# A change to a kernel

A Trainium2 kernel in raw Bass. Each change is traced through the code before it is run; then its result is given, and at the end why.

## The inputs

The reference program's inputs, by name, type and shape:

~~~text
x: float32 [2048, 512]
adj: float32 [2048, 2048]
L0_gnn_rel_pair_index: int32 [10000, 2]
L0_gnn_Wq: float32 [512, 512]
L0_gnn_bq: float32 [512]
L0_gnn_Wk: float32 [512, 512]
L0_gnn_bk: float32 [512]
L1_gnn_W_seq: float32 [512, 512]
L1_gnn_a1: float32 [32]
L1_gnn_a2: float32 [32]
L1_gnn_W_out: float32 [512, 512]
L1_gnn_b_out: float32 [512]
~~~

## The kernel

This version passes the check below. Parts that the changes do not touch are left out, as marked.

~~~python
from contextlib import ExitStack
import concourse.bass as bass
from concourse import mybir
F32 = mybir.dt.float32
BF16 = mybir.dt.bfloat16
I32 = mybir.dt.int32
U32 = mybir.dt.uint32
U8 = mybir.dt.uint8
F8 = mybir.dt.float8e4
ALU = mybir.AluOpType
ACT = mybir.ActivationFunctionType
AX = mybir.AxisListType
P = 128
N = 2048
D = 512
NT = N // P
KT = D // P
EPS = 1e-5
NREL = 1500
ET = -(-NREL // P)
NE = ET * P
E = 10000
EP = 125
EC = E // EP
PLANES = 3
HA = 8
DK = D // HA
CH = NE // 512
BIG = float(2.0 ** 100)
DIAG = 1e-7
HB = 16
DH = D // HB
DZ = DH + 1
GH = 2
NG = HB // GH
SLOPE = 0.2
SHIFT = 40.0
NEAR = 2.0
SIGNS = 0x80808080
# ... lines 40 to 42 left out
        def _(pool):
            pool.memset(t["ident"][:, :], 0.0).then_inc(s["zeroed"], 1)
            pool.memset(t["identb"][:, :], 0.0).then_inc(s["zeroed"], 1)
            pool.memset(t["offdiag"][:, :], 1.0).then_inc(s["zeroed"], 1)
            pool.wait_ge(s["zeroed"], 3)
            for m, fill in ((t["offdiag"], 0.0), (t["ident"], 1.0), (t["identb"], 1.0)):
                pool.affine_select(out=m[:, :], in_=m[:, :], compare_op=ALU.not_equal, fill=fill, base=0,
                                   pattern=[[-1, P]], channel_multiplier=1).then_inc(s["const"], 1)
        @block.vector
        def _(dve):
            dve.wait_ge(s["const"], 1)
            dve.tensor_copy(t["offdiag8"][:, :], t["offdiag"][:, :], saturate=False).then_inc(s["lasting"], 1)
ADJ_RING = 4
REL = 0x38
class At:
    def __init__(self, pair, n):
        self.pair, self.n = pair, n
    def at(self, off=0):
        return 2 * self.pair + (self.n + off)
    def half(self, off=0):
        return self.pair + (self.n + off) // 2
    def par(self, off=0):
        return (self.n + off) % 2
    def rows(self, off=0):
        return bass.ds(self.at(off) * P, P)
class FirstLayer:
    def __init__(self, nc, c):
        sb = lambda name, shape, dt=F32: c.enter_context(nc.sbuf_tensor(f"f_{name}", shape, dt))
        sem = lambda name: c.enter_context(nc.semaphore(f"f_{name}"))
# ... lines 72 to 78 left out
        self.adj_in = [sem(f"adj_in{i}") for i in range(ADJ_RING)]
        self.joined, self.cleared, self.marked, self.nbr_ready, self.low_ready, self.big_set = (
            sem("joined"), sem("cleared"), sem("marked"), sem("nbr"), sem("low"), sem("big_set"))
    def load_related(self, sp, t, it):
        for i in range(PLANES):
            sp.dma_start(self.rel[it % 2][:, i, :], t["rel_planes"][i][it * P:(it + 1) * P, :]).then_inc(self.rel_in[it % 2], 16)
    def load_adj(self, pool, io, it):
        r = it % ADJ_RING
        pool.dma_start(self.adjn[:, r, :], io["adj"][it * P:(it + 1) * P, :]).then_inc(self.adj_in[r], 16)
    def clear_diagonal(self, dve, t, it):
        own = self.adjn[:, it % ADJ_RING, it * P:(it + 1) * P].bitcast(U32)
        dve.wait_ge(self.adj_in[it % ADJ_RING], 16 * (it // ADJ_RING + 1))
        last = dve.tensor_tensor(own, own, t["offdiag8"][:, :].bitcast(U32), ALU.bitwise_and)
        last.then_inc(self.cleared if it < ET else self.nbr_ready, 1)
    def join_planes(self, dve, it):
        rel = self.rel[it % 2]
        dve.wait_ge(self.rel_in[it % 2], 16 * PLANES * (it // 2 + 1))
        for i in range(1, PLANES):
            if i > 1:
                dve.wait_ge(self.joined, (PLANES - 1) * it + i - 1)
            dve.tensor_tensor(rel[:, 0, :].bitcast(U32), rel[:, 0, :].bitcast(U32), rel[:, i, :].bitcast(U32),
                              ALU.bitwise_or).then_inc(self.joined, 1)
    def mark_related(self, dve, it):
# ... lines 102 to 106 left out
        dve.tensor_tensor(self.scored[:, :].bitcast(U32), self.rel[it % 2][:, 0, :].bitcast(U32), near,
                          ALU.bitwise_and).then_inc(self.marked, 1)
        dve.wait_ge(self.marked, it + 1)
        dve.tensor_tensor(near, near, self.scored[:, :].bitcast(U32), ALU.bitwise_xor).then_inc(self.nbr_ready, 1)
    def make_low(self, act, it):
        act.wait_ge(self.marked, it + 1)
        act.activation(self.low[it % 2][:, :], self.scored[:, :], ACT.Identity, bias=self.minus_big[:, 0:1],
                       scale=BIG).then_inc(self.low_ready, 1)
def stage1(nc, c, io, t, s, ps, f):
    sb = lambda name, shape, dt=F32: c.enter_context(nc.sbuf_tensor(name, shape, dt))
    sem = lambda name: c.enter_context(nc.semaphore(name))
# ... lines 118 to 132 left out
    CX = 4
    x_in = [sem(f"s1_x_in{i}") for i in range(NT // CX)]
    w_in = [sem(f"s1_w_in{i}") for i in range(2)]
    bias_in, rel_in = sem("s1_bias_in"), sem("s1_rel_in")
# ... lines 137 to 143 left out
    Q, K = 0, 1
    turns = [("w", K, k) for k in range(KT)] + [("h", 0, i) for i in range(ET)] + [("w", Q, k) for k in range(KT)]
    groups = [(w, dt, ch) for w, ch in ((K, 0), (K, 1), (K, 2), (Q, 0), (Q, 1), (Q, 2)) for dt in range(KT)]
    G = len(groups)
    plane_of = [e % PLANES for e in range(EC)]
    with nc.Block() as block:
        @block.sync
        def _(sp):
            def load_x(i):
                sp.dma_start(h[:, CX * i:CX * (i + 1), :], io["x"][CX * P * i:CX * P * (i + 1), :]
                             .rearrange("(t p) k -> p t k", p=P)).then_inc(x_in[i], 16)
            def load_w(i, name):
                sp.dma_start(wnat[i][:, :, :], io[name].rearrange("(t p) k -> p t k", p=P)).then_inc(w_in[i], 16)
            load_x(0)
            load_w(K, "L0_gnn_Wk")
            load_x(1)
            load_x(2)
            for i in range(PLANES):
                sp.wait_ge(plane_zero[i], 16)
            load_w(Q, "L0_gnn_Wq")
            load_x(3)
            for i in range(PLANES):
                sp.wait_ge(related[i], 16 * plane_of.count(i))
            for it in range(2):
                f.load_related(sp, t, it)
        @block.gpsimd
        def _(pool):
            pool.dma_start(rel[0:EP, :, :], io["L0_gnn_rel_pair_index"].rearrange("(p c) s -> p c s", p=EP)).then_inc(rel_in, 16)
            pool.memset(zero[:, :], 0).then_inc(zero_set, 1)
            pool.memset(ones[:, :], REL).then_inc(zero_set, 1)
            pool.memset(f.minus_big[:, :], -BIG).then_inc(f.big_set, 1)
            for i, b in enumerate((io["L0_gnn_bq"], io["L0_gnn_bk"])):
                pool.dma_start(bias[:, i, :], b.rearrange("(t p) -> p t", p=P),
                               allow_slow_non_contiguous=True).then_inc(bias_in, 16)
            pool.wait_ge(zero_set, 2)
            pool.wait_ge(x_in[0], 16)
            for i in range(PLANES):
                pool.dma_start(t["rel_planes"][i].rearrange("(t p) j -> p t j", p=P),
                               zero[:, None, :].bitcast(U8).to_broadcast([P, ET, NE])).then_inc(plane_zero[i], 16)
            for it in range(ADJ_RING):
                f.load_adj(pool, io, it)
            pool.wait_ge(flat_ready, 1)
            for e, plane in enumerate(plane_of):
                n = plane_of[:e].count(plane)
                if n:
                    pool.wait_ge(related[plane], 16 * n)
                else:
                    pool.wait_ge(plane_zero[plane], 16)
                pool.indirect_dma_start(t["rel_planes"][plane].rearrange("i (j o) -> (i j) o", o=1),
                                        bass.IndirectOffsetOnAxis(ap=flat[0:EP, e:e + 1], axis=0),
                                        ones[0:EP, 0:1], None).then_inc(related[plane], 16)
        @block.vector
        def _(dve):
            dve.wait_ge(rel_in, 16)
            dve.scalar_tensor_tensor(flat[0:EP, :], rel[0:EP, :, 0], float(NE), rel[0:EP, :, 1], ALU.mult,
                                     ALU.add).then_inc(flat_ready, 1)
            def norm(i):
                js = slice(CX * i, CX * (i + 1))
                dve.wait_ge(x_in[i], 16)
                for j in range(CX * i, CX * (i + 1)):
                    dve.bn_stats(stats[:, j, :], h[:, j, :]).then_inc(stat, 1)
                dve.wait_ge(stat, 2 * CX * i + CX)
                for j in range(CX * i, CX * (i + 1)):
                    dve.bn_aggr(mv[:, j, :], stats[:, j, :]).then_inc(stat, 1)
                dve.wait_ge(stat, 2 * CX * (i + 1))
                dve.tensor_scalar(rstd[:, js], mv[:, js, 1], EPS, None, ALU.add).then_inc(var_ready, 1)
                dve.wait_ge(std_ready, i + 1)
                dve.reciprocal(rstd[:, js], std[:, js]).then_inc(rstd_ready, 1)
                dve.wait_ge(rstd_ready, i + 1)
                dve.scalar_tensor_tensor(nmr[:, js], mv[:, js, 0], -1.0, rstd[:, js], ALU.mult, ALU.mult).then_inc(norm_ready, 1)
            def copy(lo, hi):
                for n in range(lo, hi):
                    kind, w, k = turns[n]
                    dve.wait_ge(turned, n + 1)
                    if kind == "w":
                        dve.tensor_copy(wT[w][:, k, :], ps[:, n % 4, :]).then_inc(copied, 1)
                    else:
                        dve.tensor_copy(hT[:, :, k * P:(k + 1) * P],
                                        ps[:, n % 4, :].rearrange("p (k i) -> p k i", k=KT)).then_inc(copied, 1)
            norm(0)
            copy(0, 8)
            dve.wait_ge(bias_in, 32)
            dve.tensor_scalar(bias8[:, :], bias[:, 0, :], DK ** -0.5, None, ALU.mult).then_inc(bias_ready, 1)
            norm(1)
            norm(2)
            copy(8, 16)
            norm(3)
            copy(16, 20)
            for it in range(2):
                f.clear_diagonal(dve, t, it)
                f.join_planes(dve, it)
                f.mark_related(dve, it)
        @block.scalar
        def _(act):
            def norm(i):
                js = slice(CX * i, CX * (i + 1))
                act.wait_ge(var_ready, i + 1)
                act.activation(std[:, js], rstd[:, js], ACT.Sqrt).then_inc(std_ready, 1)
                act.wait_ge(norm_ready, i + 1)
                for j in range(CX * i, CX * (i + 1)):
                    act.activation(h[:, j, :], h[:, j, :], ACT.Relu, bias=nmr[:, j:j + 1],
                                   scale=rstd[:, j:j + 1]).then_inc(h_ready, 1)
            def biased(lo, hi):
                for g in range(lo, hi):
                    w, dt, ch = groups[g]
                    act.wait_ge(proj, g + 1)
                    act.activation(f.qk[:, w, dt, ch * 512:(ch + 1) * 512], ps[:, 4 + g % 4, :], ACT.Identity,
                                   bias=bias8[:, dt:dt + 1] if w == Q else bias[:, 1, dt:dt + 1],
                                   scale=DK ** -0.5 if w == Q else 1.0).then_inc(biased_out, 1)
            for i in range(3):
                norm(i)
            act.wait_ge(bias_ready, 1)
            biased(0, 8)
            norm(3)
            biased(8, G)
            act.wait_ge(f.big_set, 1)
            for it in range(2):
                f.make_low(act, it)
        @block.tensor
        def _(pe):
            def turn(lo, hi):
                for n in range(lo, hi):
                    kind, w, k = turns[n]
                    if kind == "w":
                        pe.wait_ge(w_in[w], 16)
                    else:
                        pe.wait_ge(h_ready, k + 1)
                    if n >= 4:
                        pe.wait_ge(copied, n - 3)
                    for b in range(4):
                        src = wnat[w][:, b, k * P:(k + 1) * P] if kind == "w" else h[:, k, b * P:(b + 1) * P]
                        last = pe.transpose(ps[:, n % 4, b * P:(b + 1) * P], src, t["ident"][:, :])
                    last.then_inc(turned, 1)
            def project(lo, hi, needs):
                pe.wait_ge(copied, needs)
                for g in range(lo, hi):
                    w, dt, ch = groups[g]
                    if g >= 4:
                        pe.wait_ge(biased_out, g - 3)
                    for k in range(KT):
                        last = pe.matmul(ps[:, 4 + g % 4, :], wT[w][:, k, dt * P:(dt + 1) * P],
                                         hT[:, k, ch * 512:(ch + 1) * 512], start=(k == 0), stop=(k == KT - 1))
                    last.then_inc(proj, 1)
            pe.wait_ge(s["const"], 3)
            turn(0, 8)
            project(0, 4, 8)
            turn(8, 12)
            project(4, 8, 12)
            turn(12, 16)
            project(8, 12, 16)
            turn(16, 20)
            project(12, G, 20)
def stage2(nc, c, io, t, s, ps, f):
    sb = lambda name, shape, dt=F32: c.enter_context(nc.sbuf_tensor(name, shape, dt))
    sem = lambda name: c.enter_context(nc.semaphore(name))
    h = t["h"]
    Q, K = 0, 1
    qk, adjn, low = f.qk, f.adjn, f.low
    ex = sb("s2_exp", [P, HA, NE])
    W = [sb(f"s2_W{i}", [P, N]) for i in range(2)]
    WT = [sb(f"s2_WT{i}", [P, 2, P]) for i in range(2)]
    xt = [sb(f"s2_x{i}", [P, D]) for i in range(2)]
    negm = sb("s2_negm", [P, 2, HA])
    negd = sb("s2_negd", [P, HA])
    zs = sb("s2_zs", [P, 2, HA])
    n0 = sb("s2_n0", [P, 2])
    e0 = sb("s2_e0", [P, 3, HA])
    e1 = sb("s2_e1", [P, 3, HA])
    z = sb("s2_z", [P, HA])
    rz = sb("s2_rz", [P, HA])
    r8 = sb("s2_r8", [P, HA])
    re = sb("s2_re", [P, 2, HA])
    cd = sb("s2_cd", [P, 2])
    diag = sb("s2_diag", [P, 1])
    stats = sb("s2_stats", [P, 6])
    x_in = [sem(f"s2_x_in{i}") for i in range(2)]
    y_out = [sem(f"s2_y_out{i}") for i in range(2)]
    consts, consts_e = sem("s2_consts"), sem("s2_consts_e")
    scores, masked, exped, rowsum, efac = sem("s2_scores"), sem("s2_masked"), sem("s2_exped"), sem("s2_rowsum"), sem("s2_efac")
    fac, w_started, diag_added, added, w_ready = (sem("s2_fac"), sem("s2_w_started"), sem("s2_diag_added"), sem("s2_added"),
                                                  sem("s2_w_ready"))
    turned, turned_out, agg, summed = sem("s2_turned"), sem("s2_turned_out"), sem("s2_agg"), sem("s2_summed")
    measured, kept = sem("s2_measured"), sem("s2_kept")
    PAIRS = HA // 2
    with nc.Block() as block:
        @block.sync
        def _(sp):
            for n in range(NT):
                b = n % 2
                if n + 2 < ET:
                    sp.wait_ge(f.marked, n + 1)
                    f.load_related(sp, t, n + 2)
                if n >= 2:
                    sp.wait_ge(y_out[b], 16 * (n // 2))
                    sp.wait_ge(measured, n - 1)
                sp.dma_start(xt[b][:, :], io["x"][n * P:(n + 1) * P, :]).then_inc(x_in[b], 16)
                if n:
                    sp.wait_ge(summed, n)
                    sp.dma_start(t["x1"][(n - 1) * P:n * P, :], xt[1 - b][:, :]).then_inc(y_out[1 - b], 16)
            sp.wait_ge(summed, NT)
            sp.dma_start(t["x1"][(NT - 1) * P:, :], xt[1][:, :]).then_inc(y_out[1], 16)
            for i in range(2):
                sp.wait_ge(y_out[i], 16 * (NT // 2))
        @block.gpsimd
        def _(pool):
            pool.memset(negd[:, :], -DIAG).then_inc(consts, 1)
            pool.memset(diag[:, :], DIAG).then_inc(consts, 1)
            for n in range(ADJ_RING, NT):
                pool.wait_ge(w_started, n - ADJ_RING + 1)
                f.load_adj(pool, io, n)
        @block.tensor
        def _(pe):
            def score(n, p):
                if n or p:
                    pe.wait_ge(masked, HA * n + 2 * p)
                for ch in range(CH):
                    for half in range(2):
                        rows = slice(half * DK, (half + 1) * DK)
                        last = pe.matmul(ps[:, 3 * half + ch, :], qk[rows, Q, p, n * P:(n + 1) * P],
                                         qk[rows, K, p, ch * 512:(ch + 1) * 512], start=True, stop=True)
                        if ch == CH - 1:
                            last.then_inc(scores, 1)
            def turn(n, m):
                if m == 0:
                    pe.wait_ge(w_ready, n + 1)
                if n or m:
                    pe.wait_ge(turned_out, HA * n + m)
                for b in range(2):
                    last = pe.transpose(ps[:, 6, b * P:(b + 1) * P],
                                        W[n % 2][:, (2 * m + b) * P:(2 * m + b + 1) * P], t["ident"][:, :])
                last.then_inc(turned, 1)
            def aggregate(n, m):
                if m == 0 and n:
                    pe.wait_ge(summed, n)
                pe.wait_ge(turned_out, HA * n + m + 1)
                for b in range(2):
                    last = pe.matmul(ps[:, 7, :], WT[m % 2][:, b, :], h[:, 2 * m + b, :],
                                     start=(m == 0 and b == 0), stop=(m == HA - 1 and b == 1))
                last.then_inc(agg, 1)
            def step(n):
                for p in range(PAIRS):
                    if n + 1 < ET:
                        score(n + 1, p)
                    if n > 0:
                        for m in (2 * p, 2 * p + 1):
                            turn(n - 1, m)
                            if m:
                                aggregate(n - 1, m - 1)
                if n > 0:
                    aggregate(n - 1, HA - 1)
            for n in range(-1, NT + 1):
                step(n)
        @block.scalar
        def _(act):
            act.wait_ge(consts, 2)
            act.activation(e0[:, 2, :], negd[:, :], ACT.Exp).then_inc(consts_e, 1)
            act.activation(e1[:, 2, :], negd[:, :], ACT.Exp, bias=diag[:, 0:1]).then_inc(consts_e, 1)
            def start_w(n):
                act.wait_ge(fac, 6 * (n + 1))
                if n >= 2:
                    act.wait_ge(turned, HA * (n - 1))
                act.activation(W[n % 2][:, :], adjn[:, n % ADJ_RING, :], ACT.Copy, scale=cd[:, 0:1]).then_inc(w_started, 1)
            def count(n):
                act.wait_ge(f.nbr_ready, n + 1)
                if n >= 2:
                    act.wait_ge(fac, 6 * (n - 1))
                act.activation(adjn[:, n % ADJ_RING, :], adjn[:, n % ADJ_RING, :], ACT.Copy, saturate=False,
                               accum_out=n0[:, n % 2:n % 2 + 1]).then_inc(rowsum, 1)
            def exp(n, hd):
                b = n % 2
                act.wait_ge(masked, HA * n + hd + 1)
                act.activation(ex[:, hd, :], ex[:, hd, :], ACT.Exp, bias=negm[:, b, hd:hd + 1], scale=-1.0,
                               accum_out=zs[:, b, hd:hd + 1]).then_inc(exped, 1)
            def turned_copy(n, m):
                act.wait_ge(turned, HA * n + m + 1)
                if n or m >= 2:
                    act.wait_ge(agg, HA * n + m - 1)
                act.activation(WT[m % 2][:, :, :], ps[:, 6, 0:2 * P].rearrange("p (b i) -> p b i", b=2),
                               ACT.Copy).then_inc(turned_out, 1)
            def step(n):
                b = (n + 1) % 2
                if 0 <= n < NT:
                    start_w(n)
                if n + 1 < NT:
                    count(n + 1)
                for hd in range(HA):
                    if hd == 4 and 2 <= n + 2 < ET and n >= 0:
                        f.make_low(act, n + 2)
                    if n > 0:
                        turned_copy(n - 1, hd)
                    if n + 1 < ET:
                        exp(n + 1, hd)
                if n + 1 < ET:
                    act.activation(e0[:, b, :], negm[:, b, :], ACT.Exp).then_inc(efac, 1)
                    act.activation(e1[:, b, :], negm[:, b, :], ACT.Exp, bias=diag[:, 0:1]).then_inc(efac, 1)
            for n in range(-1, NT + 1):
                step(n)
        @block.vector
        def _(dve):
            dve.wait_ge(consts_e, 2)
            def finish(n):
                dve.wait_ge(agg, HA * (n + 1))
                dve.wait_ge(x_in[n % 2], 16 * (n // 2 + 1))
                dve.tensor_tensor(xt[n % 2][:, :], xt[n % 2][:, :], ps[:, 7, :], ALU.add).then_inc(summed, 1)
            def measure(n):
                dve.wait_ge(summed, n + 1)
                if n:
                    dve.wait_ge(kept, n)
                dve.bn_stats(stats[:, :], xt[n % 2][:, :]).then_inc(measured, 1)
                dve.wait_ge(measured, n + 1)
                dve.tensor_copy(t["stats"][:, n, :], stats[:, :]).then_inc(kept, 1)
            def factors(n):
                b, links, related = n % 2, 6 * n, n < ET
                k = b if related else 2
                dve.wait_ge(rowsum, n + 1)
                if n:
                    dve.wait_ge(w_started, n)
                if related:
                    dve.wait_ge(exped, HA * (n + 1))
                    dve.wait_ge(efac, 2 * (n + 1))
                    dve.scalar_tensor_tensor(z[:, :], e0[:, k, :], n0[:, b:b + 1], zs[:, b, :], ALU.mult,
                                             ALU.add).then_inc(fac, 1)
                    dve.wait_ge(fac, links + 1)
                    dve.tensor_tensor(z[:, :], z[:, :], e1[:, k, :], ALU.add).then_inc(fac, 1)
                else:
                    dve.scalar_tensor_tensor(z[:, :], e0[:, k, :], n0[:, b:b + 1], e1[:, k, :], ALU.mult,
                                             ALU.add).then_inc(fac, 2)
                dve.wait_ge(fac, links + 2)
                dve.reciprocal(rz[:, :], z[:, :]).then_inc(fac, 1)
                dve.wait_ge(fac, links + 3)
                dve.tensor_scalar(r8[:, :], rz[:, :], 1.0 / HA, None, ALU.mult).then_inc(fac, 1)
                dve.scalar_tensor_tensor(re[:, 0, :], rz[:, :], 1.0 / HA, e0[:, k, :], ALU.mult, ALU.mult,
                                         accum_out=cd[:, 0:1]).then_inc(fac, 1)
                dve.scalar_tensor_tensor(re[:, 1, :], rz[:, :], 1.0 / HA, e1[:, k, :], ALU.mult, ALU.mult,
                                         accum_out=cd[:, 1:2]).then_inc(fac, 1)
            def add_diagonal(n):
                own = W[n % 2][:, n * P:(n + 1) * P]
                dve.wait_ge(fac, 6 * (n + 1))
                dve.wait_ge(w_started, n + 1)
                dve.scalar_tensor_tensor(own, t["ident"][:, :], cd[:, 1:2], own, ALU.mult, ALU.add
                                         ).then_inc(diag_added if n < ET else w_ready, 1)
            def add_head(n, hd):
                dve.wait_ge(*((added, (HA - 1) * n + hd) if hd else (diag_added, n + 1)))
                dve.scalar_tensor_tensor(W[n % 2][:, 0:NE], ex[:, hd, :], r8[:, hd:hd + 1], W[n % 2][:, 0:NE], ALU.mult,
                                         ALU.add).then_inc(added if hd < HA - 1 else w_ready, 1)
            def mask(n, hd):
                dve.wait_ge(scores, HA * n + hd + 1)
                dve.wait_ge(f.low_ready, n + 1)
                if n:
                    dve.wait_ge(*((added, (HA - 1) * (n - 1) + hd + 1) if hd < HA - 1 else (w_ready, n)))
                dve.tensor_tensor_reduce(ex[:, hd, :], ps[:, 3 * (hd % 2):3 * (hd % 2) + 3, :].rearrange("p c j -> p (c j)"),
                                         low[n % 2][:, :], -1.0, -DIAG, ALU.add, ALU.min,
                                         accum_out=negm[:, n % 2, hd:hd + 1]).then_inc(masked, 1)
            def step(n):
                if n >= 2:
                    finish(n - 2)
                    measure(n - 2)
                if 0 <= n < NT:
                    if n + 2 < ET:
                        f.join_planes(dve, n + 2)
                    factors(n)
                    if n + 2 < NT:
                        f.clear_diagonal(dve, t, n + 2)
                    if n + 2 < ET:
                        f.mark_related(dve, n + 2)
                    add_diagonal(n)
                for p in range(PAIRS):
                    for hd in (2 * p, 2 * p + 1):
                        if 0 <= n < ET:
                            add_head(n, hd)
                    for hd in (2 * p, 2 * p + 1):
                        if n + 1 < ET:
                            mask(n + 1, hd)
            for n in range(-1, NT + 1):
                step(n)
            finish(NT - 1)
            measure(NT - 1)
def stage3(nc, c, io, t, s, ps):
    sb = lambda name, shape, dt=F32: c.enter_context(nc.sbuf_tensor(name, shape, dt))
    sem = lambda name: c.enter_context(nc.semaphore(name))
    seq, adjT, nadjT = t["seq"], t["adjT"], t["nadjT"]
    xs = sb("s3_x", [P, NT, D])
    wseq = sb("s3_w", [P, KT, D])
    mv = sb("s3_mv", [P, NT, 2])
    std = sb("s3_std", [P, NT])
    rstd = sb("s3_rstd", [P, NT])
    nmr = sb("s3_nmr", [P, NT])
    hb = [sb(f"s3_h{i}", [P, D]) for i in range(2)]
    hT = [sb(f"s3_hT{i}", [P, KT, P]) for i in range(2)]
    a12 = sb("s3_a", [P, 2, DH])
    prod = [sb(f"s3_prod{i}", [P, 2, D]) for i in range(2)]
    adjb = [sb(f"s3_adj{i}", [P, N], BF16) for i in range(2)]
    sc = sb("s3_sc", [P, 2, HB, NT])
    top = sb("s3_top", [P, HB])
    topa = sb("s3_topa", [P, HB])
    d = sb("s3_d", [P, HB, NT])
    u = sb("s3_u", [P, HB, NT])
    m = sb("s3_m", [P, HB, NT])
    wexp = sb("s3_wexp", [P, 2, HB, NT])
    shift = sb("s3_shift", [P, 1])
    s1T = sb("s3_s1T", [P, 2, P])
    chunks = ((0, 2), (2, 4), (4, 8), (8, 12), (12, NT))
    x_in = [sem(f"s3_x_in{i}") for i in range(len(chunks))]
    w_in, a_in = sem("s3_w_in"), sem("s3_a_in")
    adj_in = [sem(f"s3_adj_in{i}") for i in range(2)]
    consts, stat, var_ready, std_ready, norm_ready = (sem("s3_consts"), sem("s3_stat"), sem("s3_var"), sem("s3_std"),
                                                      sem("s3_norm"))
    h_ready, h_turned, hT_ready, adj_turned, adj_out_a, adj_out_v, seq_psum, seq_ready, prods, scored = (
        sem("s3_h"), sem("s3_h_turned"), sem("s3_hT"), sem("s3_adj_turned"), sem("s3_adj_out_a"), sem("s3_adj_out_v"),
        sem("s3_seq_psum"), sem("s3_seq"), sem("s3_prods"), sem("s3_scored"))
    topped, top_all, chain, expd, sT_psum, sT_ready, rows_out = (sem("s3_topped"), sem("s3_top_all"), sem("s3_chain"),
                                                                sem("s3_expd"), sem("s3_sT_psum"), sem("s3_sT"),
                                                                sem("s3_rows_out"))
    def steps(eng, step):
        for it in (0, 1):
            step(At(0, it), True)
        with eng.Fori(0, (NT - 2) // 2) as pair:
            for n in (2, 3):
                step(At(pair, n), False)
    with nc.Block() as block:
        @block.sync
        def _(sp):
            for i, (lo, hi) in enumerate(chunks):
                if i == 1:
                    sp.wait_ge(w_in, 16)
                sp.dma_start(xs[:, lo:hi, :], t["x1"][lo * P:hi * P, :].rearrange("(t p) k -> p t k", p=P)).then_inc(x_in[i], 16)
                if i == 0:
                    sp.dma_start(wseq[:, :, :], io["L1_gnn_W_seq"].rearrange("(t p) n -> p t n", p=P)).then_inc(w_in, 16)
                    for k, a in enumerate((io["L1_gnn_a1"], io["L1_gnn_a2"])):
                        sp.dma_start(a12[:, k, :], a.rearrange("(o d) -> o d", o=1).to_broadcast([P, DH])).then_inc(a_in, 16)
            sp.wait_ge(sT_ready, 2)
            for g in range(2):
                sp.dma_start(t["s1_rows"].rearrange("h (t i) -> (h t) i", i=P)[g * P:(g + 1) * P, :],
                             s1T[:, g, :]).then_inc(rows_out, 16)
            sp.wait_ge(rows_out, 32)
        @block.gpsimd
        def _(pool):
            pool.memset(shift[:, :], SHIFT).then_inc(consts, 1)
            for i in range(2):
                pool.wait_ge(*((x_in[0], 16), (w_in, 16))[i])
                pool.dma_start(adjb[i][:, :], io["adj"][i * P:(i + 1) * P, :]).then_inc(adj_in[i], 16)
            def load_adj(it):
                pool.wait_ge(adj_turned, 2 * it.at(-1))
                pool.dma_start(adjb[it.par()][:, :], io["adj"][it.rows(), :]).then_inc(adj_in[it.par()], 16)
            def products(it, first=False):
                b = it.par()
                pool.wait_ge(seq_ready, it.at(1))
                if not first:
                    pool.wait_ge(scored, 2 * it.at(-1))
                for i in range(2):
                    pool.tensor_tensor(prod[b][:, i, :].rearrange("p (h d) -> p h d", h=HB),
                                       seq[:, it.at(), :].rearrange("p (h d) -> p h d", h=HB),
                                       a12[:, i, None, :].to_broadcast([P, HB, DH]), ALU.mult).then_inc(prods, 1)
            pool.wait_ge(a_in, 32)
            for it in (0, 1):
                load_adj(At(0, it + 2))
                products(At(0, it), True)
            with pool.Fori(0, (NT - 4) // 2) as pair:
                for n in (2, 3):
                    load_adj(At(pair, n + 2))
                    products(At(pair, n))
            for it in (NT - 2, NT - 1):
                products(At(0, it))
            pool.wait_ge(topped, 1)
            pool.partition_all_reduce(topa[:, :], top[:, :], P, bass.bass_isa.ReduceOp.max).then_inc(top_all, 1)
        @block.vector
        def _(dve):
            for i in range(NT):
                dve.bn_aggr(mv[:, i, :], t["stats"][:, i, :]).then_inc(stat, 1)
            dve.wait_ge(stat, NT)
            dve.tensor_scalar(rstd[:, :], mv[:, :, 1], EPS, None, ALU.add).then_inc(var_ready, 1)
            dve.wait_ge(std_ready, 1)
            dve.reciprocal(rstd[:, :], std[:, :]).then_inc(var_ready, 1)
            dve.wait_ge(var_ready, 2)
            dve.scalar_tensor_tensor(nmr[:, :], mv[:, :, 0], -1.0, rstd[:, :], ALU.mult, ALU.mult).then_inc(norm_ready, 1)
            def turned_h(it, first=False):
                b = it.par()
                dve.wait_ge(h_turned, it.at(1))
                if not first:
                    dve.wait_ge(seq_psum, it.at(-1))
                dve.tensor_copy(hT[b][:, :, :], ps[:, b, :].rearrange("p (k i) -> p k i", k=KT)).then_inc(hT_ready, 1)
# ... lines 625 to 653 left out
            def link(ins):
                steps_done[0] += 1
                ins.then_inc(chain, 1)
                dve.wait_ge(chain, steps_done[0])
# ... lines 658 to 673 left out
        def _(act):
            act.wait_ge(var_ready, 1)
            act.activation(std[:, :], rstd[:, :], ACT.Sqrt).then_inc(std_ready, 1)
            act.wait_ge(norm_ready, 1)
            def relu(it, first):
                if not first:
                    act.wait_ge(h_turned, it.at(-1))
                act.activation(hb[it.par()][:, :], xs[:, it.at(), :], ACT.Relu, bias=nmr[:, bass.ds(it.at(), 1)],
                               scale=rstd[:, bass.ds(it.at(), 1)]).then_inc(h_ready, 1)
            def turned_adj(it):
                act.wait_ge(adj_turned, 2 * it.at() + 1)
                act.activation(adjT[:, 0:8, it.rows()], ps[:, 2, :].bitcast(BF16).rearrange("p (j i) -> p j i", j=8),
                               ACT.Copy, scale=NEAR, saturate=False).then_inc(adj_out_a, 1)
            def projected(it):
                act.wait_ge(seq_psum, it.at(1))
                act.activation(seq[:, it.at(), :], ps[:, 4 + it.par(), :], ACT.Copy).then_inc(seq_ready, 1)
            act.wait_ge(x_in[0], 16)
            relu(At(0, 0), True)
            relu(At(0, 1), True)
            for i, (lo, hi) in list(enumerate(chunks))[1:]:
                act.wait_ge(x_in[i], 16)
                for n in range(lo - 2, hi - 2):
                    relu(At(0, n + 2), False)
                    projected(At(0, n))
                    turned_adj(At(0, n))
            for it in (NT - 2, NT - 1):
                projected(At(0, it))
                turned_adj(At(0, it))
            act.wait_ge(consts, 1)
            act.wait_ge(chain, 1)
            for k, scale in ((0, 1.0), (1, SLOPE)):
                act.activation(t["e"][:, k, :, :].rearrange("p t h -> p h t"), d[:, :, :], ACT.Exp, bias=shift[:, 0:1],
                               scale=scale).then_inc(expd, 1)
            act.wait_ge(chain, 5)
            for k in range(2):
                act.activation(t["w"][:, :, :, k], wexp[:, k, :, :], ACT.Exp).then_inc(expd, 1)
        @block.tensor
        def _(pe):
            def turn(it, first):
                b = it.par()
                pe.wait_ge(h_ready, it.at(1))
                if not first:
                    pe.wait_ge(hT_ready, it.at(-1))
                for k in range(KT):
                    last = pe.transpose(ps[:, b, k * P:(k + 1) * P], hb[b][:, k * P:(k + 1) * P], t["ident"][:, :])
                last.then_inc(h_turned, 1)
            def step(it, first, last_tile=False):
                b = it.par()
                if not last_tile:
                    turn(At(it.pair, it.n + 1), first and b == 0)
                if first and b == 0:
                    pe.wait_ge(w_in, 16)
                pe.wait_ge(hT_ready, it.at(1))
                if not first:
                    pe.wait_ge(seq_ready, it.at(-1))
                for k in range(KT):
                    last = pe.matmul(ps[:, 4 + b, :], hT[b][:, k, :], wseq[:, k, :], start=(k == 0), stop=(k == KT - 1))
                last.then_inc(seq_psum, 1)
                pe.wait_ge(adj_in[b], 16 * (it.half() + 1))
                for half, out in ((0, adj_out_a), (1, adj_out_v)):
                    if not (first and b == 0):
                        pe.wait_ge(out, it.at())
                    for j in range(8):
                        last = pe.transpose(ps[:, 2 + half, :].bitcast(BF16)[:, j * P:(j + 1) * P],
                                            adjb[b][:, (8 * half + j) * P:(8 * half + j + 1) * P], t["identb"][:, :])
                    last.then_inc(adj_turned, 1)
            turn(At(0, 0), True)
            step(At(0, 0), True)
            step(At(0, 1), True)
            with pe.Fori(0, (NT - 4) // 2) as pair:
                for n in (2, 3):
                    step(At(pair, n), False)
            step(At(0, NT - 2), False)
            step(At(0, NT - 1), False, last_tile=True)
            pe.wait_ge(scored, 2 * NT)
            for g in range(2):
                if g:
                    pe.wait_ge(sT_ready, g)
                pe.transpose(ps[:, 6, g * P:(g + 1) * P],
                             sc[:, 0, 8 * g:8 * g + 8, :].rearrange("p h t -> p (h t)"), t["ident"][:, :]).then_inc(sT_psum, 1)
HALF = N // 2
HT = HALF // P
VECTOR_SIGN = (3, 8, 13)
FAR = (1, 4, 6, 9, 11, 14)
NS = NT - len(VECTOR_SIGN)
LAG = 4
CZ = 2 * DZ
def stage4(nc, c, io, t, s, ps):
    sb = lambda name, shape, dt=F32: c.enter_context(nc.sbuf_tensor(f"s4_{name}", shape, dt))
    sem = lambda name: c.enter_context(nc.semaphore(f"s4_{name}"))
    seq, adjT, nadjT = t["seq"], t["adjT"], t["nadjT"]
    V = sb("V", [P, 2, NT, 3, CZ], BF16)
# ... lines 766 to 776 left out
    psum_done, bank_free = ([sem(f"{n}{i}") for i in range(2)] for n in ("psum_done", "bank_free"))
    summed, scaled, joined, inverse, normed = sem("summed"), sem("scaled"), sem("joined"), sem("inverse"), sem("normed")
    with nc.Block() as block:
        @block.sync
        def _(sp):
            def load(n, b):
                sp.dma_start(s1b[b][:, :], t["s1_rows"][n:n + 1, :].to_broadcast([P, N])).then_inc(s1_in[b], 16)
            load(0, 0)
            load(1, 1)
            for n in range(HB - 2):
                sp.wait_ge(mask_ready, NT * (n + 1))
                load(n + 2, n % 2)
        @block.scalar
        def _(act):
            def part(m, b, p):
                act.wait_ge(*((value, 2 * (m + 1)) if p == 0 else (rest, m + 1)))
                if p == 0 and m >= 2:
                    act.wait_ge(psum_done[1], m - 1)
                act.activation(V[:, b, :, p, :], tmp[:, :, :], ACT.Copy).then_inc(hi_out if p == 0 else mid_out, 1)
            def head(n, b):
                act.wait_ge(s1_in[b], 8 * (n - b) + 16)
                for j in range(NT):
                    if j not in VECTOR_SIGN:
                        if j < NT - 1:
                            act.wait_ge(mask_used, (NT - 1) * n + j + 1)
                        elif n > 0:
                            act.wait_ge(psum_done[1], n)
                        act.activation(masks[:, j, :], s1b[b][:, :], ACT.Relu, bias=t["s2"][:, n, 0, j:j + 1], scale=BIG,
                                       saturate=False).then_inc(signs, 1)
                    if j in (5, 11) and n < HB - 1:
                        part(n + 1, 1 - b, 0 if j == 5 else 1)
            part(0, 0, 0)
            part(0, 0, 1)
            for n in range(HB):
                head(n, n % 2)
        @block.vector
        def _(dve):
# ... lines 814 to 824 left out
            def take_off(m, b, p):
                dve.wait_ge(hi_out if p == 0 else mid_out, m + 1)
                out = tmp[:, :, :] if p == 0 else V[:, b, :, 2, :]
                dve.tensor_tensor(out, tmp[:, :, :], V[:, b, :, p, :], ALU.subtract).then_inc(rest if p == 0 else split, 1)
# ... lines 829 to 833 left out
            def mask(n, j):
                if j in VECTOR_SIGN:
                    dve.wait_ge(vector_signs, len(VECTOR_SIGN) * n + VECTOR_SIGN.index(j) + 1)
                else:
                    dve.wait_ge(signs, NS * n + sum(x not in VECTOR_SIGN for x in range(j)) + 1)
                dve.tensor_tensor(masks[:, j, :].bitcast(U32), masks[:, j, :].bitcast(U32), adjT[:, j, :].bitcast(U32),
                                  ALU.bitwise_and).then_inc(mask_ready, 1)
# ... lines 841 to 844 left out
            def sum_parts(n, half):
                dve.wait_ge(psum_done[half], n + 1)
                if n > 0:
                    dve.wait_ge(scaled, n)
                    dve.wait_ge(joined, n)
                dve.reduce_sum(sums[:, half * HT:(half + 1) * HT, :, :].rearrange("p t k d -> p t (k d)"),
                               ps[:, 4 * half:4 * half + 4, :].rearrange("p b (u c) -> p (b u) c", u=2)[:, :, 0:3 * CZ]
                               .rearrange("p t (s c) -> p t c s", s=3), AX.X).then_inc(summed, 1)
                dve.wait_ge(summed, 2 * n + half + 1)
                dve.sem_inc(bank_free[half], 1)
            def scale(n):
                dve.wait_ge(summed, 2 * n + 2)
                dve.tensor_tensor(sums[:, :, :, :], sums[:, :, :, :],
                                  t["w"][:, n, :, :, None].to_broadcast([P, NT, 2, DZ]), ALU.mult).then_inc(scaled, 1)
# ... lines 859 to 863 left out
            def invert(n):
                dve.wait_ge(joined, n + 1)
                dve.reciprocal(rz[:, :], hid[:, :, DH]).then_inc(inverse, 1)
# ... lines 867 to 910 left out
        def _(pe):
            pe.sem_inc(mask_used, NT - 1)
            def step(n, b, half, j):
                base = 4 * half
                if j == 0:
                    pe.wait_ge(bank_free[half], n + 1)
                pe.wait_ge(mask_ready, NT * n + j + 1)
                if j in FAR:
                    pe.wait_ge(far_ready, len(FAR) * n + FAR.index(j) + 1)
                for i in range(HT):
                    cols = slice(half * HALF + i * P, half * HALF + (i + 1) * P)
                    out = ps[:, base + i // 2, 256 * (i % 2):256 * (i % 2) + 3 * CZ].rearrange("p (s c) -> p s c", s=3)
                    first = dict(start=(j == 0 and i % 2 == 0), stop=False, skip_group_check=True)
                    then = dict(start=False, stop=(j == NT - 1), skip_group_check=True)
                    if j in FAR:
                        pe.matmul(out[:, :, 0:DZ], masks[:, j, cols], V[:, b, j, :, 0:DZ], **first)
                        last = pe.matmul(out[:, :, DZ:CZ], fars[:, FAR.index(j), cols], V[:, b, j, :, DZ:CZ], **then)
                    else:
                        pe.matmul(out, masks[:, j, cols], V[:, b, j, :, :], **first)
                        last = pe.matmul(out[:, :, DZ:CZ], nadjT[:, j, cols], V[:, b, j, :, DZ:CZ], **then)
                if j == NT - 1:
                    last.then_inc(psum_done[half], 1)
                if half and j < NT - 1:
                    last.then_inc(mask_used, 1)
            def head(n, b):
                pe.wait_ge(split, n + 1)
                for j in range(NT):
                    step(n, b, 0, j)
                    if j >= LAG:
                        step(n, b, 1, j - LAG)
                for j in range(NT - LAG, NT):
                    step(n, b, 1, j)
            for n in range(HB):
                head(n, n % 2)
def stage5(nc, c, io, out, t, s, ps):
    sb = lambda name, shape, dt=F32: c.enter_context(nc.sbuf_tensor(name, shape, dt))
    sem = lambda name: c.enter_context(nc.semaphore(name))
    wout = sb("s5_w", [P, KT, D])
    bout = sb("s5_b", [P, D])
    hid = t["seq"]
    x1 = sb("s5_x", [P, NT, D])
    hT = [sb(f"s5_hT{i}", [P, KT, P]) for i in range(2)]
    v = [sb(f"s5_v{i}", [P, D]) for i in range(2)]
    e = [sb(f"s5_e{i}", [P, D]) for i in range(2)]
    w_in = sem("s5_w_in")
    chunks = ((0, 2), (2, 4), (4, 8), (8, 12), (12, NT))
    x_in = [sem(f"s5_x_in{i}") for i in range(len(chunks))]
    y_out = sem("s5_y_out")
    turned, turned_out, proj, biased, low, expd, added, done = (
        sem("s5_turned"), sem("s5_turned_out"), sem("s5_proj"), sem("s5_biased"),
        sem("s5_low"), sem("s5_expd"), sem("s5_added"), sem("s5_done"))
    with nc.Block() as block:
        @block.sync
        def _(sp):
            for i, (lo, hi) in enumerate(chunks):
                ts, rows = slice(lo, hi), slice(P * lo, P * hi)
                if i == 1:
                    sp.wait_ge(w_in, 32)
                if i == 0:
                    sp.dma_start(wout[:, :, :], io["L1_gnn_W_out"].rearrange("(t p) n -> p t n", p=P)).then_inc(w_in, 16)
                    sp.dma_start(bout[:, :], io["L1_gnn_b_out"].rearrange("(o d) -> o d", o=1).to_broadcast([P, D])
                                 ).then_inc(w_in, 16)
                sp.dma_start(x1[:, ts, :], t["x1"][rows, :].rearrange("(t p) d -> p t d", p=P)).then_inc(x_in[i], 16)
        @block.vector
        def _(dve):
            def begin(it, first):
                b = it.par()
                if not first:
                    dve.wait_ge(done, it.at(-1))
                dve.wait_ge(proj, it.at(1))
                dve.tensor_tensor(v[b][:, :], ps[:, 2 + b, :], bout[:, :], ALU.add).then_inc(biased, 1)
                dve.wait_ge(biased, it.at(1))
                if not first:
                    dve.wait_ge(added, it.at(-1))
                dve.tensor_scalar(e[b][:, :], v[b][:, :], 0.0, None, ALU.min).then_inc(low, 1)
            def finish(it):
                b = it.par()
                dve.wait_ge(expd, it.at(1))
                dve.scalar_tensor_tensor(e[b][:, :], e[b][:, :], -1.0, x1[:, it.at(), :], ALU.add, ALU.add).then_inc(added, 1)
                dve.wait_ge(added, it.at(1))
                dve.scalar_tensor_tensor(x1[:, it.at(), :], v[b][:, :], 0.0, e[b][:, :], ALU.max, ALU.add).then_inc(done, 1)
            dve.wait_ge(w_in, 32)
            dve.wait_ge(x_in[0], 16)
            for n in (0, 1):
                begin(At(0, n), True)
            finish(At(0, 0))
            dve.wait_ge(x_in[1], 16)
            for i, (lo, hi) in list(enumerate(chunks))[2:]:
                dve.wait_ge(x_in[i], 16)
                with dve.Fori(lo // 2 - 1, hi // 2 - 1) as pair:
                    for n in (0, 1):
                        begin(At(pair, n), False)
                        finish(At(pair, n - 1))
            for it in (NT - 2, NT - 1):
                begin(At(0, it), False)
                finish(At(0, it - 1))
            finish(At(0, NT - 1))
        @block.tensor
        def _(pe):
            def turn(it, first):
                b = it.par()
                if not first:
                    pe.wait_ge(turned_out, it.at(-1))
                for k in range(KT):
                    last = pe.transpose(ps[:, b, k * P:(k + 1) * P], hid[:, it.at(), k * P:(k + 1) * P], t["ident"][:, :])
                last.then_inc(turned, 1)
            def project(it, first):
                b = it.par()
                pe.wait_ge(turned_out, it.at(1))
                if not first:
                    pe.wait_ge(biased, it.at(-1))
                for k in range(KT):
                    last = pe.matmul(ps[:, 2 + b, :], hT[b][:, k, :], wout[:, k, :], start=(k == 0), stop=(k == KT - 1))
                last.then_inc(proj, 1)
            turn(At(0, 0), True)
            turn(At(0, 1), True)
            pe.wait_ge(w_in, 32)
            project(At(0, 0), True)
            turn(At(0, 2), False)
            project(At(0, 1), True)
            turn(At(0, 3), False)
            for n in range(2, NT - 2):
                project(At(0, n), False)
                turn(At(0, n + 2), False)
            for it in (NT - 2, NT - 1):
                project(At(0, it), False)
        @block.scalar
        def _(act):
            def copy(it, first):
                b = it.par()
                act.wait_ge(turned, it.at(1))
                if not first:
                    act.wait_ge(proj, it.at(-1))
                act.activation(hT[b][:, :, :], ps[:, b, :].rearrange("p (k i) -> p k i", k=KT), ACT.Copy).then_inc(turned_out, 1)
            def exp(it):
                b = it.par()
                act.wait_ge(low, it.at(1))
                act.activation(e[b][:, :], e[b][:, :], ACT.Exp).then_inc(expd, 1)
            copy(At(0, 0), True)
            copy(At(0, 1), True)
            with act.Fori(0, (NT - 2) // 2) as pair:
                for n in (0, 1):
                    exp(At(pair, n))
                    copy(At(pair, n + 2), False)
            for it in (NT - 2, NT - 1):
                exp(At(0, it))
        @block.gpsimd
        def _(pool):
            with pool.Fori(0, NT // 2) as pair:
                for n in (0, 1):
                    it = At(pair, n)
                    pool.wait_ge(done, it.at(1))
                    pool.dma_start(out[it.rows(), :], x1[:, it.at(), :]).then_inc(y_out, 16)
            pool.wait_ge(y_out, 16 * NT)
INS = ["x", "adj", "L0_gnn_rel_pair_index", "L0_gnn_Wq", "L0_gnn_bq", "L0_gnn_Wk", "L0_gnn_bk", "L1_gnn_W_seq",
       "L1_gnn_a1", "L1_gnn_a2", "L1_gnn_W_out", "L1_gnn_b_out"]
def build(nc, io, out, kind="Internal", upto=5):
    dram = lambda name, shape, dt=F32: nc.dram_tensor(name, shape, dt, kind=kind).ap()
    t = {
        "rel_planes": [dram(f"rel_planes{i}", [NE, NE], U8) for i in range(PLANES)], "x1": dram("x1", [N, D]),
        "s1_rows": dram("s1_rows", [HB, N]),
    }
    with ExitStack() as c:
        t["ident"] = c.enter_context(nc.sbuf_tensor("ident", [P, P], F32))
        t["identb"] = c.enter_context(nc.sbuf_tensor("identb", [P, P], BF16))
        t["offdiag"] = c.enter_context(nc.sbuf_tensor("offdiag", [P, P], BF16))
        t["offdiag8"] = c.enter_context(nc.sbuf_tensor("offdiag8", [P, P], F8))
        ps = c.enter_context(nc.psum_tensor("psum", [P, 8, 512], F32))
        s = {n: c.enter_context(nc.semaphore(n)) for n in ("zeroed", "const", "lasting")}
        t["stats"] = c.enter_context(nc.sbuf_tensor("stats", [P, NT, 6], F32))
        make_constants(nc, t, s)
        with ExitStack() as first:
            t["h"] = first.enter_context(nc.sbuf_tensor("h", [P, NT, D], F32))
            f = FirstLayer(nc, first)
            with ExitStack() as part:
                stage1(nc, part, io, t, s, ps, f)
            if upto >= 2:
                with ExitStack() as part:
                    stage2(nc, part, io, t, s, ps, f)
        if upto >= 3:
            with ExitStack() as second:
                sb = lambda name, shape, dt=F32: second.enter_context(nc.sbuf_tensor(name, shape, dt))
                t["seq"] = sb("seq", [P, NT, D])
                t["lasting"] = s["lasting"]
                with ExitStack() as attention:
                    sb = lambda name, shape, dt=F32: attention.enter_context(nc.sbuf_tensor(name, shape, dt))
# ... lines 1097 to 1100 left out
                    with ExitStack() as part:
                        stage3(nc, part, io, t, s, ps)
                    if upto >= 4:
                        with ExitStack() as part:
                            stage4(nc, part, io, t, s, ps)
                if upto >= 5:
                    with ExitStack() as part:
                        stage5(nc, part, io, out, t, s, ps)
def kernel(**inputs):
    import numpy as np
    import concourse.bacc as bacc
    from concourse.bass_utils import run_bass_kernel_spmd as run
    nc = bacc.Bacc("TRN2", target_bir_lowering=False, num_devices=1)
    arrays, io = {}, {}
    for name in INS:
        a = np.ascontiguousarray(inputs[name])
        arrays[f"in_{name}"] = a
        io[name] = nc.dram_tensor(f"in_{name}", a.shape, mybir.dt.from_np(a.dtype), kind="ExternalInput").ap()
    out = nc.dram_tensor("out", [N, D], F32, kind="ExternalOutput").ap()
    build(nc, io, out)
    return run(nc, [arrays], core_ids=[0]).results[0]["out"]
~~~

## The check

Each version is built for the chip and then run in the instruction-level simulator with its race detector on. The run must end, and the outputs must be finite and agree with the reference within bounds. A version can fail by a data race, a semaphore race, a deadlock, NaN or inf, wrong values, a read of memory that it has not written, or a refusal by the build. The simulator fills memory that was never written with NaN and refuses most reads of bytes that still belong to an earlier tile. The race detector takes semaphore waits and drains, with what follows from them, as order. Queue order serves between TensorE's matmuls and transposes, except in the row-tile case below; on another engine it does not order a compute instruction's write after an earlier compute instruction's read, whatever the distance. It also counts as data races, when nothing orders them, two engines on one PSUM bank and 32-partition quadrant, reads included; two matmuls from different row tiles of one tiling mode into one bank and quadrant; and two Pool instructions in which different Q7 cores both read or both write the same 16 partitions, the cores being counted from each operand's start partition. A wait on an engine's compute instruction covers its earlier compute instructions. Most reads of SBUF or PSUM bytes last written under another tensor's name are refused, padding included.

## Change 1, to the kernel above

~~~diff
--- before.py
+++ after.py
@@ -328,20 +328,22 @@
     with nc.Block() as block:
         @block.sync
         def _(sp):
+            def load_x(n):
+                sp.dma_start(xt[n % 2][:, :], io["x"][n * P:(n + 1) * P, :]).then_inc(x_in[n % 2], 16)
+            for n in range(2):
+                sp.wait_ge(f.marked, n + 1)
+                f.load_related(sp, t, n + 2)
+                load_x(n)
             for n in range(NT):
-                b = n % 2
-                if n + 2 < ET:
-                    sp.wait_ge(f.marked, n + 1)
-                    f.load_related(sp, t, n + 2)
-                if n >= 2:
-                    sp.wait_ge(y_out[b], 16 * (n // 2))
-                    sp.wait_ge(measured, n - 1)
-                sp.dma_start(xt[b][:, :], io["x"][n * P:(n + 1) * P, :]).then_inc(x_in[b], 16)
-                if n:
-                    sp.wait_ge(summed, n)
-                    sp.dma_start(t["x1"][(n - 1) * P:n * P, :], xt[1 - b][:, :]).then_inc(y_out[1 - b], 16)
-            sp.wait_ge(summed, NT)
-            sp.dma_start(t["x1"][(NT - 1) * P:, :], xt[1][:, :]).then_inc(y_out[1], 16)
+                sp.wait_ge(summed, n + 1)
+                sp.dma_start(t["x1"][n * P:(n + 1) * P, :], xt[n % 2][:, :]).then_inc(y_out[n % 2], 16)
+                if n + 4 < ET:
+                    sp.wait_ge(f.marked, n + 3)
+                    f.load_related(sp, t, n + 4)
+                if n + 2 < NT:
+                    sp.wait_ge(measured, n + 1)
+                    sp.wait_ge(y_out[n % 2], 16 * (n // 2 + 1))
+                    load_x(n + 2)
             for i in range(2):
                 sp.wait_ge(y_out[i], 16 * (NT // 2))
         @block.gpsimd
@@ -424,9 +426,9 @@
                 b = (n + 1) % 2
                 if 0 <= n < NT:
                     start_w(n)
-                if n + 1 < NT:
-                    count(n + 1)
                 for hd in range(HA):
+                    if hd == 1 and n + 1 < NT:
+                        count(n + 1)
                     if hd == 4 and 2 <= n + 2 < ET and n >= 0:
                         f.make_low(act, n + 2)
                     if n > 0:
@@ -495,13 +497,13 @@
                                          low[n % 2][:, :], -1.0, -DIAG, ALU.add, ALU.min,
                                          accum_out=negm[:, n % 2, hd:hd + 1]).then_inc(masked, 1)
             def step(n):
-                if n >= 2:
-                    finish(n - 2)
-                    measure(n - 2)
                 if 0 <= n < NT:
                     if n + 2 < ET:
                         f.join_planes(dve, n + 2)
                     factors(n)
+                if n >= 2:
+                    finish(n - 2)
+                if 0 <= n < NT:
                     if n + 2 < NT:
                         f.clear_diagonal(dve, t, n + 2)
                     if n + 2 < ET:
@@ -511,6 +513,8 @@
                     for hd in (2 * p, 2 * p + 1):
                         if 0 <= n < ET:
                             add_head(n, hd)
+                    if p == 1 and n >= 2:
+                        measure(n - 2)
                     for hd in (2 * p, 2 * p + 1):
                         if n + 1 < ET:
                             mask(n + 1, hd)
~~~

### Trace

1. The diff, hunk by hunk.
   - Stage 2 SP queue: a prologue loads relation tiles 2 and 3 and x tiles 0 and 1. Each trip of the main loop then begins with a wait on `summed`, followed by the store, `load_related(n + 4)` and the x reload. It touches `xt`, `f.rel`, `x_in`, `y_out`, `rel_in`, and waits on `marked`, `summed`, `measured`.
   - ACT `step`: `count(n + 1)` moves from before the head loop to hd == 1. It touches `adjn`, `n0`, `rowsum`.
   - DVE `step`: `join_planes(n + 2)` and `factors(n)` now come before `finish(n - 2)`. It touches `rel`, `joined`, `fac`, `xt`, bank 7, `summed`.
   - DVE head loop: `measure(n - 2)` moves to p == 1, between the add_heads and the masks. It touches `stats`, `measured`, `kept`.

2. SP prologue. ET = ceil(1500/128) = 12 and NT = 16. For n = 0, `sp.wait_ge(f.marked, n + 1)` needs marked 1, then load_related(2) goes to rel[0]. For n = 1 it needs marked 2, then load_related(3) goes to rel[1]. Stage 1 ends its DVE stream with `for it in range(2)`, which calls `mark_related` for 0 and 1. Its printed tail increments `marked` once per call, so marked reaches 2. The buffer being refilled was last read by the `bitwise_and` carrying that increment, so the overwrite is ordered. Both x loads go to fresh `xt` buffers. The prologue finishes.

3. SP main loop, relation loads by trip:
   - n = 0: wait summed 1, store tile 0, wait marked 3, load_related(4), wait measured 1, wait y_out[0] 16, load x 2.
   - n = 1: wait summed 2, store tile 1, wait marked 4, load_related(5), and so on.
   - n = 7: wait summed 8, wait marked 10, load_related(11), the last relation tile.
   - n = 15: wait summed 16 and store only.

   Tile n + 4 is therefore issued only after summed n + 1. The question is whether DVE can produce summed n + 1 without first needing tile n + 4.

4. The increments of `summed`. The only one in stage 2 is in `finish(n)`: `...ALU.add).then_inc(summed, 1)`. `finish(n - 2)` is called under `if n >= 2`, so summed 1 comes from finish(0) in DVE step 2. The order in step 2 after the change is:
   - `if n + 2 < ET: f.join_planes(dve, n + 2)` gives join_planes(4), since 4 < 12;
   - `factors(2)`;
   - `finish(0)`.

5. What join_planes(4) waits for: `dve.wait_ge(self.rel_in[it % 2], 16 * PLANES * (it // 2 + 1))` is rel_in[0] >= 16 * 3 * 3 = 144. Each load_related adds 3 * 16 = 48. Stage 1 loads tile 0 (48), and the prologue loads tile 2 (96). The next even tile is 4, and SP issues it in trip 0 after `sp.wait_ge(summed, n + 1)`, that is, summed 1.

   So SP stands at summed 1 until finish(0), while DVE stands at rel_in[0] >= 144, ahead of finish(0) in its own stream. Each waits on the other. No other queue calls `load_related` in stage 2 and no other instruction increments `summed`. The cycle is closed.

6. Was this cycle present before the change? The old SP trip n = 1 also waited on summed 1 before trip n = 2 issued load_related(4). But the old DVE step 2 began with `finish(n - 2)`, ahead of join_planes(4), so summed 1 came first. Moving finish behind the join is what turns the same SP order into a cycle.

7. Does execution reach that point? DVE steps -1, 0 and 1 were tried against the other queues.
   - Step -1: masks of tile 0 need scores from PE step -1, and low_ready 1 from stage 1.
   - Step 0: join_planes(2) needs rel_in[0] >= 96, met by the prologue. factors(0) needs rowsum 1, exped 8 and efac 2. ACT step -1 supplies them: exp(0,0), count(0) at hd 1, the other exps, then e0 and e1.
   - Step 1: join_planes(3) needs rel_in[1] >= 96, met by tiles 1 and 3. factors(1) needs rowsum 2, from count(1) in ACT step 0.
   - ACT step 0 also does make_low(2), which needs marked 3, given by mark_related(2) in DVE step 0.
   - PE step 1 scores tile 2 and turns and aggregates tile 0. aggregate(0, 0) has no `summed` wait because its n is 0.

   No wait here needs summed, so DVE arrives at step 2.

8. The moved `count`. For n + 1 = 2 in ACT step 1 it waits nbr_ready 3, from mark_related(2) in DVE step 0, and fac 6 before writing n0[:, 0:1]. factors(0) reads that n0 column at fac increment 1 of 6, so the overwrite is ordered. The in-place write of adjn slot 2 is followed by start_w(2) on ACT, which waits fac 18; factors(2) itself waits rowsum 3, so that order holds through semaphores. This move adds no fault.

9. The moved `measure`. It waits `summed, n + 1` before reading xt and `kept, n` before rewriting stats. SP reloads xt only after `sp.wait_ge(measured, n + 1)` and the y_out wait for the store, so both readers of the buffer are covered. The masks that follow measure do not touch xt. The line is sound, though it is never reached.

10. Could a race be reported earlier? Up to the stall, the new orders are the prologue loads (step 2) and the count move (step 8), both closed by semaphores. Part of mark_related is left out, and nothing here rests on it. The Trainium skill's page on debugging hangs lists an unsatisfiable set of semaphore waits as a cause of a hang, which is this shape.

11. Weighing. The finding is certain on every schedule: SP waits for summed 1, which sits behind DVE's wait for rel_in[0] = 144, which only SP's later load can supply. The other hunks close. The forecast is a deadlock in stage 2 at DVE step 2, with PE, ACT and Pool then running dry behind it.

Verdict before the run: it deadlocks (chance of passing: 2 in 100).

### Result

The version deadlocked.

~~~text
DeadlockException: Deadlock detected!
simulate(): machine quiescent with 11 timeline(s) still parked — deadlock:
  Core 0: DVE waits for SP, SP waits for DVE.
  The program has branches, so an instruction said to be still to come may never run.
  Core 0: DVE is stuck at I-3089 (TensorTensor, kernel.py:99): f_rel_in0 (Sem103) is 96 and must be >= 144. SP I-927 (DMACopy, kernel.py:84) would add 16, but comes 1 instruction after I-925, where SP is stuck; 11 more instructions would add to it.
  Core 0: SP is stuck at I-925 (DMACopy, kernel.py:339): s2_summed (Sem161) is 0 and must be >= 1. DVE I-3107 (TensorTensor, kernel.py:449) would add 1, but comes 11 instructions after I-3089, where DVE is stuck; 15 more instructions would add to it.
  Core 0: ACT is stuck at I-2292 (EventSemaphore, just before kernel.py:407): s2_fac (Sem153) is 12 and must be >= 18. DVE I-3096 (TensorScalarPtr, kernel.py:466) would add 1, but comes 4 instructions after I-3089, where DVE is stuck; 79 more instructions would add to it.
  Core 0: PL is stuck at I-1041 (DMACopy, kernel.py:87): s2_w_started (Sem154) is 2 and must be >= 3. ACT I-2293 (Activation, kernel.py:407) would add 1, but comes 1 instruction after I-22
~~~

## Trying a fix

Step 5 found this cycle: DVE at kernel.py:99 needs f_rel_in0 144 and has 96, while SP at kernel.py:339 needs s2_summed 1 and has 0. The repair must issue relation tile n + 4 before the wait for summed n + 1, keeping its marked wait.

~~~diff
--- before.py
+++ after.py
@@ -336,9 +336,9 @@
                 load_x(n)
             for n in range(NT):
-                sp.wait_ge(summed, n + 1)
-                sp.dma_start(t["x1"][n * P:(n + 1) * P, :], xt[n % 2][:, :]).then_inc(y_out[n % 2], 16)
                 if n + 4 < ET:
                     sp.wait_ge(f.marked, n + 3)
                     f.load_related(sp, t, n + 4)
+                sp.wait_ge(summed, n + 1)
+                sp.dma_start(t["x1"][n * P:(n + 1) * P, :], xt[n % 2][:, :]).then_inc(y_out[n % 2], 16)
                 if n + 2 < NT:
                     sp.wait_ge(measured, n + 1)
~~~

marked n + 3 comes from DVE step n, and trip n - 1 needs only measured n from step n + 1. Tile n + 4 is therefore issued before its join in step n + 2. The marked wait still guards its buffer. Beyond the old stall, finish, measure and count keep their semaphore waits, and the fac waits cover DVE's earlier cd and r8 reads. The left-out lines of mark_related remain a small risk. Chance of passing: 91 in 100.

The patched version passed the check.

The run confirms that the cycle is gone in the simulator with its race detector; the patched version was not run on a chip. The patch cures the fault and keeps the change's moves on DVE and ACT; it gives up only the SP order that put the `summed` wait and the store ahead of the relation load in each trip. The cause's "must" is too strong: `finish(n - 2)` ahead of `join_planes` would also do, taking back part of the change. The forecast's "needs only measured n" is false: trip n - 1 also waits for `summed` n and `y_out`.

## Why change 1 failed

The rule comes from the code: each queue takes its waits in order. Before the change, DVE ran `finish(n - 2)` ahead of the join, which protected the same SP order. A chip would hang too, since the same semaphore counts can never be met; the Trainium skill's page on debugging hangs lists unsatisfiable semaphore waits as a cause. A chip was not run.

The trace in hindsight. The forecast of a deadlock was right, and step 5 decided it. Steps 4 and 6 hold as well: they set out the new order and the old one.

The result settles step 7: execution does reach DVE step 2, with fac at 12 after two factors calls. The moved `count` and `measure` (steps 8 and 9) raised no second fault, and the patched version keeps both moves. Step 10 noted the left-out part of `mark_related`; its printed tail is enough for the count of `marked`.

To carry over. When a consumer's wait is moved ahead of a signal in one queue, and the loads it needs are reissued in another queue, check for each such load whether it sits behind a wait for a count of that signal that is reached only after the consumer's wait. A wait for an earlier count is safe in this respect: in the patched version the load of tile n + 4 still follows the wait for `summed` n.
